# A change to a kernel

A Trainium2 kernel in Tile for eight cores. Each change is traced through the code before it is run; then its result is given, and at the end why.

## The inputs

From the reference program:

~~~python
kernel_name = 'mk_adj_resnorm_d2_adj_r2_54c998'
~~~

The reference program's inputs, by name, type and shape, before any split over the cores:

~~~text
x: bfloat16 [8, 2048, 128]
adj: bfloat16 [8, 2048, 2048]
L0_gnn_W: bfloat16 [128, 128]
L0_gnn_a: bfloat16 [128, 1]
L0_gnn_ln_g: bfloat16 [128]
L0_gnn_ln_b: bfloat16 [128]
L0_gnn_W1: bfloat16 [128, 128]
L0_gnn_b1: bfloat16 [128]
L0_gnn_W2: bfloat16 [128, 128]
L0_gnn_b2: bfloat16 [128]
L0_gnn_W3: bfloat16 [128, 128]
L0_gnn_b3: bfloat16 [128]
L1_gnn_W_proj: bfloat16 [128, 128]
L1_gnn_a_w: bfloat16 [1, 65]
L1_gnn_bias: bfloat16 [128]
~~~

## The kernel

This version passes the check below.

~~~python
import concourse.bass as bass
from concourse import mybir
from concourse.bass import MemoryType
from concourse.masks import make_identity
BF = mybir.dt.bfloat16
F32 = mybir.dt.float32
A = mybir.AluOpType
AF = mybir.ActivationFunctionType
AX = mybir.AxisListType
N = 2048
F = 128
NT = 16
H = 4
CT = 8
EPS = 1e-5
def input_shard_spec():
    b = ("core_a", "core_b", "hbm")
    return {"x": (b, None, None), "adj": (b, None, None)}
def kernel(tc, ins, outs):
    nc = tc.nc
    V, S, G, T = nc.vector, nc.scalar, nc.gpsimd, nc.tensor
    x = ins["x"][0]
    adj = ins["adj"][0]
    out = outs[0]
    nc.scalar.preload_act_table_set("natural_log_exp_and_others")
    import contextlib
    from collections import deque
    ET = mybir.EngineType
    with contextlib.ExitStack() as st:
        const = st.enter_context(tc.tile_pool(name="const", bufs=1))
        zp = st.enter_context(tc.tile_pool(name="zp", bufs=1, space=MemoryType.PSUM))
        ap_ = st.enter_context(tc.tile_pool(name="ap", bufs=1, space=MemoryType.PSUM))
        strm = st.enter_context(tc.tile_pool(name="strm", bufs=2))
        pc0 = st.enter_context(tc.tile_pool(name="pc0", bufs=1))
        wk = st.enter_context(tc.tile_pool(name="wk", bufs=1))
        dram = st.enter_context(tc.tile_pool(name="dram", bufs=1, space=MemoryType.DRAM))
        l0cm = tc.tile_pool(name="l0", bufs=1)
        l0 = l0cm.__enter__()
        def zt(k, shape, dt):
            return zp.tile(shape, dt, name=f"z{k}", tag=f"z{k}")
        def acct(shape, dt):
            return ap_.tile(shape, dt, name="acc", tag="acc")
        ms = tc.manual_schedule(engines={ET.PE, ET.Activation, ET.DVE, ET.Pool, ET.SP})
        st.enter_context(ms)
        def load(name, ap, shape, pool=const, eng=nc.scalar):
            t = pool.tile(shape, BF, name=name)
            eng.dma_start(out=t[:], in_=ap)
            return t
        aw = ins["L1_gnn_a_w"]
        xs = l0.tile([128, NT, F], BF, name="xs")
        blk = l0.tile([128, NT, 64], BF, name="blk")
        xsrc = x.rearrange("(t p) f -> p t f", p=128)
        nc.sync.dma_start(out=xs[:, 0:8], in_=xsrc[:, 0:8])
        W_ = load("W_", ins["L0_gnn_W"][:, :], [128, 128], l0)
        a_ = load("a_", ins["L0_gnn_a"][:, :], [128, 1], l0)
        weh = load("weh", aw[0, 64:65].partition_broadcast(128), [128, 1], l0)
        for hf in range(2):
            src = bass.AP(adj.tensor, adj.offset + hf * (64 * N + 64), [[N, 64], [128 * N + 128, NT], [1, 64]])
            nc.sync.dma_start(out=blk[64 * hf:64 * hf + 64], in_=src)
        nc.sync.dma_start(out=xs[:, 8:16], in_=xsrc[:, 8:16])
        ads = {}
        def adload(i):
            ads[i] = strm.tile([128, N], BF, name="ad", tag="ad", bufs=2)
            nc.sync.dma_start(out=ads[i][:], in_=adj[i * 128:(i + 1) * 128, :])
        adload(0)
        W1 = load("W1", ins["L0_gnn_W1"][:, :], [128, 128], l0)
        W2 = load("W2", ins["L0_gnn_W2"][:, :], [128, 128], l0)
        W3 = load("W3", ins["L0_gnn_W3"][:, :], [128, 128], l0)
        adload(1)
        idt = const.tile([128, 128], BF, name="idt")
        make_identity(nc, idt[:])
        Wp = load("Wp", ins["L1_gnn_W_proj"][:, :], [128, 128], l0, nc.gpsimd)
        wlr = l0.tile([128, 2], BF, name="wlr")
        for k in range(2):
            nc.gpsimd.dma_start(out=wlr[:, k:k + 1], in_=bass.AP(aw[0, 0:64].tensor, aw[0, 0:64].offset + 32 * k, [[0, 4], [1, 32], [1, 1]]))
        b1h = load("b1h", ins["L0_gnn_b1"][:].unsqueeze(1), [128, 1], l0, nc.gpsimd)
        b2h = load("b2h", ins["L0_gnn_b2"][:].unsqueeze(1), [128, 1], l0, nc.gpsimd)
        b3r = load("b3r", ins["L0_gnn_b3"][:].unsqueeze(0), [1, 128], l0, nc.gpsimd)
        lnb = load("lnb", ins["L0_gnn_ln_b"][:].partition_broadcast(128), [128, 128], l0, nc.gpsimd)
        lng = load("lng", ins["L0_gnn_ln_g"][:].partition_broadcast(128), [128, 128], l0, nc.gpsimd)
        bia = load("bia", ins["L1_gnn_bias"][:].partition_broadcast(128), [128, 128], const, nc.gpsimd)
        LR = l0.tile([128, 8], BF, name="LR")
        V.memset(LR[:], 0.0)
        ones1 = const.tile([1, 128], BF, name="ones1")
        V.memset(ones1[:], 1.0)
        zero = const.tile([128, 264], BF, name="zero")
        V.memset(zero[:], 0.0)
        epsc = const.tile([128, 1], F32, name="epsc")
        V.memset(epsc[:], EPS)
        w08 = const.tile([128, 1], F32, name="w08")
        w02 = const.tile([128, 1], F32, name="w02")
        wpen = const.tile([128, 1], F32, name="wpen")
        HT = 8
        Pbs = [l0.tile([128, HT, 128], BF, name=f"Pb{k}") for k in range(2)]
        V.memset(Pbs[0][:], 0.0)
        V.memset(Pbs[1][:], 0.0)
        warm = zt(0, [128, 1024], F32)
        for k in range(24):
            T.matmul(warm[:, (k % 2) * 512:(k % 2) * 512 + 264], zero[:, 0:128], zero[:], start=True, stop=True)
        x1 = const.tile([128, NT, F], BF, name="x1")
        g = const.tile([128, NT, H, 33], BF, name="g")
        g2 = const.tile([128, NT, H, 33], BF, name="g2")
        cc = const.tile([128, NT, H], F32, name="cc")
        ncc = const.tile([128, NT, H], F32, name="ncc")
        el = const.tile([128, NT, H], BF, name="el")
        U = [pc0.tile([128, N], BF, name=f"U{i}") for i in range(CT)]
        AT = [None, None]
        AT[0] = pc0.tile([128, NT, 1024], BF, name="AT0")
        def prep_u(i, k):
            q = slice(k * 1024, k * 1024 + 1024)
            S.activation(U[i][:, q], ads[i][:, q], AF.Exp, scale=w08[:, 0:1])
        adm = {}
        def prep_m(i):
            pen = strm.tile([128, N], BF, name="pen", tag="pen", bufs=2)
            V.tensor_scalar(pen[:], ads[i][:], 1e-5, wpen[:, 0:1], A.is_le, A.mult)
            nc.gpsimd.dma_start(out=pen[:], in_=adj[i * 128:(i + 1) * 128, :], accum_op=A.add)
            adm[i] = pen
        pts = {}
        def prep_t(i, k):
            pts[i] = zt(k, [128, NT, 128], BF)
            for j in range(NT):
                T.transpose(pts[i][:, j, :], adm[i][:, j * 128:(j + 1) * 128], idt[:])
        def prep_x(i, k):
            c, t = divmod(i, CT)
            q = slice(k * 8, k * 8 + 8)
            S.activation(AT[c][:, q, t * 128:(t + 1) * 128], pts[i][:, q, :], AF.Exp, scale=w02[:, 0:1])
        def rstd_of(mv, nt, pool, nm):
            lnv = pool.tile([128, nt], F32, name=nm + "l", tag=nm + "l")
            S.activation(lnv[:], mv[:, :, 1], AF.Ln, bias=epsc[:, 0:1])
            r = pool.tile([128, nt], F32, name=nm + "r", tag=nm + "r")
            S.activation(r[:], lnv[:], AF.Exp, scale=-0.5)
            return r
        b1 = const.tile([128, 1], F32, name="b1")
        b2 = const.tile([128, 1], F32, name="b2")
        WT = l0.tile([128, 128], BF, name="WT")
        WpT = l0.tile([128, 128], BF, name="WpT")
        sm = l0.tile([128, 16], BF, name="sm")
        xb = l0.tile([128, NT, F], BF, name="xb")
        def setup_a():
            V.tensor_scalar(w08[:], weh[:], 0.8, None, A.mult)
            V.tensor_scalar(w02[:], weh[:], 0.2, None, A.mult)
            V.tensor_scalar(wpen[:], weh[:], -1e36, None, A.mult)
            wT_ps = zt(2, [128, 128], BF)
            T.transpose(wT_ps[:], W_[:], idt[:])
            V.tensor_copy(WT[:], wT_ps[:])
            sm_ps = zt(2, [128, 16], F32)
            T.matmul(sm_ps[:, 0:1], WT[:], a_[:], start=True, stop=True)
            V.tensor_copy(sm[:, 0:1], sm_ps[:, 0:1])
        def setup_b():
            V.tensor_copy(b1[:], b1h[:])
            V.tensor_copy(b2[:], b2h[:])
            for h in range(H):
                q = slice(32 * h, 32 * h + 32)
                V.tensor_copy(LR[q, h:h + 5:4], wlr[q, :])
            wpT_ps = acct([128, 128], BF)
            T.transpose(wpT_ps[:], Wp[:], idt[:])
            V.tensor_copy(WpT[:], wpT_ps[:])
            sm_ps = acct([128, 16], F32)
            T.matmul(sm_ps[:, 1:9], Wp[:], LR[:], start=True, stop=True)
            V.tensor_copy(sm[:, 1:9], sm_ps[:, 1:9])
        def l0_half(hv):
            t0 = hv * HT
            ts = slice(t0, t0 + HT)
            def lt(shape, dt, nm):
                return l0.tile(shape, dt, name=f"{nm}_{hv}")
            xT_ps = zt(hv, [128, HT, 128], BF)
            for t in range(HT):
                T.transpose(xT_ps[:, t, :], xs[:, t0 + t, :], idt[:])
            xT = lt([128, HT, 128], BF, "xT")
            V.tensor_copy(xT[:], xT_ps[:])
            yield
            e_ps = acct([128, 1024], F32)
            for t in range(HT):
                T.matmul(e_ps[:, t:t + 1], xT[:, t, :], sm[:, 0:1], start=True, stop=True)
            e = lt([128, HT], F32, "e")
            e0 = lt([128, HT], F32, "e0")
            V.tensor_copy(e0[:], e_ps[:, 0:HT])
            V.scalar_tensor_tensor(e[:], e0[:], 0.2, e0[:], A.mult, A.max)
            wh_ps = zt(hv, [128, HT, 128], F32)
            for t in range(HT):
                T.matmul(wh_ps[:, t, :], xT[:, t, :], W_[:], start=True, stop=True)
            Wh = lt([128, HT, 128], BF, "Wh")
            S.activation(Wh[:], wh_ps[:], AF.Copy)
            yield
            lg = lt([128, HT, 64], F32, "lg")
            V.tensor_tensor(lg[:], blk[:, ts, :], e[:].unsqueeze(2).to_broadcast([128, HT, 64]), A.mult)
            mx = lt([128, HT], F32, "mx")
            V.tensor_reduce(mx[:], lg[:], AX.X, A.max)
            V.tensor_tensor(lg[:], lg[:], mx[:].unsqueeze(2).to_broadcast([128, HT, 64]), A.subtract)
            pe = lt([128, HT, 64], BF, "pe")
            S.activation(pe[:], lg[:], AF.Exp)
            yield
            sme = lt([128, HT], F32, "sme")
            V.tensor_reduce(sme[:], pe[:], AX.X, A.add)
            rs = lt([128, HT], F32, "rs")
            V.reciprocal(rs[:], sme[:])
            Pb = Pbs[hv]
            for hf in range(2):
                q = slice(64 * hf, 64 * hf + 64)
                V.tensor_tensor(Pb[q, :, q], pe[q], rs[q].unsqueeze(2).to_broadcast([64, HT, 64]), A.mult)
            PT_ps = zt(hv, [128, HT, 128], BF)
            for t in range(HT):
                T.transpose(PT_ps[:, t, :], Pb[:, t, :], idt[:])
            yield
            PT = lt([128, HT, 128], BF, "PT")
            V.tensor_copy(PT[:], PT_ps[:])
            oT_ps = zt(hv, [128, HT, 128], F32)
            for t in range(HT):
                T.matmul(oT_ps[:, t, :], Wh[:, t, :], PT[:, t, :], start=True, stop=True)
            oT = lt([128, 1024], BF, "oT")
            S.activation(oT[:], oT_ps[:].rearrange("p a b -> p (a b)"), AF.Copy)
            yield
            prev = oT
            for nm, W, b in (("y1", W1, b1), ("y2", W2, b2)):
                yp = zt(hv, [128, 1024], F32)
                for k in range(2):
                    T.matmul(yp[:, k * 512:(k + 1) * 512], W[:], prev[:, k * 512:(k + 1) * 512], start=True, stop=True)
                y = lt([128, 1024], BF, nm)
                S.activation(y[:], yp[:], AF.Identity, bias=b[:, 0:1])
                yield
                y01 = l0.tile([128, 1024], BF, name="y01", tag="y01", bufs=2)
                V.tensor_scalar(y01[:], y[:], 0.01, None, A.mult)
                V.tensor_tensor(y[:], y[:], y01[:], A.max)
                prev = y
            zz = zt(hv, [128, HT, 128], F32)
            for t in range(HT):
                T.matmul(zz[:, t, :], PT[:, t, :], Wh[:, t, :], start=True, stop=False)
                T.matmul(zz[:, t, :], ones1[:], b3r[:], start=False, stop=False)
                T.matmul(zz[:, t, :], prev[:, t * 128:(t + 1) * 128], W3[:], start=False, stop=True)
            yield
            st6 = lt([128, HT, 6], F32, "st6")
            mv = lt([128, HT, 2], F32, "mv")
            for t in range(HT):
                V.bn_stats(st6[:, t, :], zz[:, t, :])
            for t in range(HT):
                V.bn_aggr(mv[:, t, :], st6[:, t, :])
            r = rstd_of(mv, HT, l0, f"ra{hv}")
            yield
            zn = lt([128, HT, 128], BF, "zn")
            V.tensor_tensor(zn[:], zz[:], mv[:, :, 0].unsqueeze(2).to_broadcast([128, HT, 128]), A.subtract)
            V.tensor_tensor(zn[:], zn[:], r[:].unsqueeze(2).to_broadcast([128, HT, 128]), A.mult)
            V.tensor_tensor(zn[:], zn[:], lng[:].unsqueeze(1).to_broadcast([128, HT, 128]), A.mult)
            V.tensor_tensor(zn[:], zn[:], xb[:, ts, :], A.add)
            yield
            st6 = lt([128, HT, 6], F32, "st6b")
            mv = lt([128, HT, 2], F32, "mvb")
            for t in range(HT):
                V.bn_stats(st6[:, t, :], zn[:, t, :])
            for t in range(HT):
                V.bn_aggr(mv[:, t, :], st6[:, t, :])
            r = rstd_of(mv, HT, l0, f"rb{hv}")
            yield
            V.tensor_tensor(zn[:], zn[:], mv[:, :, 0].unsqueeze(2).to_broadcast([128, HT, 128]), A.subtract)
            V.tensor_tensor(x1[:, ts, :], zn[:], r[:].unsqueeze(2).to_broadcast([128, HT, 128]), A.mult)
            xT_ps = zt(hv, [128, HT, 128], BF)
            for t in range(HT):
                T.transpose(xT_ps[:, t, :], x1[:, t0 + t, :], idt[:])
            yield
            x1T = lt([128, HT, 128], BF, "x1T")
            V.tensor_copy(x1T[:], xT_ps[:])
            s_ps = acct([128, 1024], F32)
            for t in range(HT):
                T.matmul(s_ps[:, t * 8:t * 8 + 8], x1T[:, t, :], sm[:, 1:9], start=True, stop=True)
            sv = s_ps[:, 0:HT * 8].rearrange("p (t k) -> p t k", k=8)
            h_ps = zt(hv, [128, HT, H, 32], F32)
            for t in range(HT):
                T.matmul(h_ps[:, t].rearrange("p h d -> p (h d)"), x1T[:, t, :], WpT[:], start=True, stop=True)
            S.activation(el[:, ts, :], sv[:, :, 0:4], AF.Exp, scale=0.8)
            es = lt([128, HT, H], F32, "es")
            S.activation(es[:], sv[:, :, 4:8], AF.Exp)
            S.activation(cc[:, ts, :], sv[:, :, 4:8], AF.Exp, scale=-0.8)
            es2 = lt([128, HT, H], F32, "es2")
            S.activation(es2[:], sv[:, :, 4:8], AF.Exp, scale=0.2)
            yield
            if hv == 0:
                mkD(0, 0)
            V.tensor_scalar(ncc[:, ts, :], cc[:, ts, :], -1.0, None, A.mult)
            V.tensor_copy(g[:, ts, :, 32], es[:])
            V.tensor_copy(g2[:, ts, :, 32], es2[:])
            V.tensor_tensor(g[:, ts, :, 0:32], h_ps[:], es[:].unsqueeze(3).to_broadcast([128, HT, H, 32]), A.mult)
            V.tensor_tensor(g2[:, ts, :, 0:32], h_ps[:], es2[:].unsqueeze(3).to_broadcast([128, HT, H, 32]), A.mult)
        Ds = {}
        def mkD(c, pr, part=None):
            if part is None:
                part = range(CT)
            if (c, pr) not in Ds:
                Ds[c, pr] = wk.tile([128, CT, 2, 128], BF, name="D", tag="D", bufs=2)
            for t in part:
                pass
            V.tensor_tensor(Ds[c, pr][:], idt[:].unsqueeze(1).unsqueeze(1).to_broadcast([128, CT, 2, 128]),
                            el[:, c * CT:c * CT + CT, pr * 2:pr * 2 + 2].unsqueeze(3).to_broadcast([128, CT, 2, 128]), A.mult)
        gens = [l0_half(0), l0_half(1)]
        def L(hv):
            return lambda: next(gens[hv], None)
        def XB():
            G.tensor_tensor(xb[:], xs[:], lnb[:].unsqueeze(1).to_broadcast([128, NT, F]), A.add)
        pieces = deque()
        for i in range(CT):
            pieces.extend([("u", i, 0), ("u", i, 1), ("x", i, 0), ("x", i, 1)])
        def pp(cnt):
            def f():
                for _ in range(cnt):
                    if not pieces:
                        return
                    k, i, q = pieces.popleft()
                    if k == "u":
                        if q == 0:
                            prep_m(i)
                        else:
                            prep_t(i, 2)
                        prep_u(i, q)
                        if q == 1 and i + 2 < CT:
                            adload(i + 2)
                    else:
                        prep_x(i, q)
            return f
        a, b = L(0), L(1)
        P1, P2, P3 = pp(1), pp(2), pp(3)
        for f in (setup_a, a, P1, a, b, P1, setup_b, a, b, P1, XB, a, b, P1, a, b, P1, a, b, P1, a, b, P2, a, b,
                  P3, a, b, P3, a, b, P3, a, b, P3, a, b, P3, a, P3, b, a, P3, b, P3, a, b, b, b, b, pp(32)):
            f()
        for gn in gens:
            assert next(gn, "x") == "x"
        l0cm.__exit__(None, None, None)
        pc1 = st.enter_context(tc.tile_pool(name="pc1", bufs=1))
        U += [pc1.tile([128, N], BF, name=f"U{i}") for i in range(CT, NT)]
        AT[1] = pc1.tile([128, NT, 1024], BF, name="AT1")
        SEQ = [list("DPDA" * 4 + "PADPDA" + "PADPDA" + "DPDA"), list("DPDAPA" * 4 + "DPDA" + "DPDA")]
        def stage_units(c, pr):
            us, js, open_ = [], iter(range(NT)), {}
            for k in SEQ[c]:
                cl = "D" if k == "D" else "R"
                if cl in open_:
                    us.append((c, pr, open_.pop(cl), 1, k, cl))
                else:
                    open_[cl] = next(js)
                    us.append((c, pr, open_[cl], 0, k, cl))
            assert not open_ and len(us) == 32
            return us
        LAG = {"D": 2, "A": 3, "P": 5}
        rot = [0]
        side = deque()
        ags = {}
        def epi_steps(c):
            ag = ags[c]
            xc = x1[:, c * CT:(c + 1) * CT, :]
            y = wk.tile([128, CT, F], BF, name="y", tag="y", bufs=1)
            st6 = wk.tile([128, CT, 6], F32, name="fst", tag="fst")
            mv = wk.tile([128, CT, 2], F32, name="fmv", tag="fmv")
            V.tensor_tensor(y[:], ag[:], xc, A.add)
            yield
            V.tensor_tensor(y[:], y[:], bia[:].unsqueeze(1).to_broadcast([128, CT, F]), A.add)
            yield
            V.tensor_scalar(ag[:], y[:], 0.5, None, A.mult)
            V.tensor_tensor(y[:], y[:], ag[:], A.max)
            yield
            V.tensor_tensor(y[:], y[:], xc, A.add)
            yield
            for t in range(CT):
                V.bn_stats(st6[:, t, :], y[:, t, :])
                V.bn_aggr(mv[:, t, :], st6[:, t, :])
                if t % 2:
                    yield
            r = rstd_of(mv, CT, wk, "rf")
            yield
            o = wk.tile([128, CT, F], BF, name="o", tag="o", bufs=1)
            for t in range(CT):
                V.tensor_scalar(o[:, t, :], y[:, t, :], mv[:, t, 0:1], r[:, t:t + 1], A.subtract, A.mult)
                if t % 4 == 3:
                    yield
            sd = dram.tile([128, CT * F], BF, name=f"sd{c}")
            nc.sync.dma_start(out=sd[:], in_=o[:].rearrange("p t f -> p (t f)"))
            rv = dram.tile([8, 128, CT * F], BF, name=f"rv{c}")
            with tc.collective(replica_groups=[list(range(8))], shared_outs=[rv[:]], sems=1) as cl:
                (recv,) = cl.sems
                inc = cl.remote_dma_broadcast_einops(rv[:], sd[:], remote_sem=recv, repeat="R p f -> S R p f")
                cl.wait_inc(recv, inc, acquire=[rv[:]])
            for r8 in range(8):
                nc.sync.dma_start(
                    out=out[r8, c * 1024:(c + 1) * 1024, :].rearrange("(t p) f -> p t f", p=128),
                    in_=rv[r8].rearrange("p (t f) -> p t f", t=CT))
        def gen_side(gn):
            def f():
                if next(gn, "x") != "x":
                    side.appendleft(f)
            return f
        accs = {}
        def evac(stg):
            c, pr = stg
            acc = accs[stg]
            if pr == 0:
                ags[c] = wk.tile([128, CT, F], BF, name="ag", tag="ag", bufs=1)
            ag = ags[c]
            for b in range(2):
                av = acc[:, b, 0:264].rearrange("p (t h d) -> p t h d", t=4, h=2)
                rd = wk.tile([128, 4, 2], F32, name="rd", tag="rd", bufs=2)
                V.reciprocal(rd[:], av[:, :, :, 32])
                V.tensor_tensor(ag[:, b * 4:b * 4 + 4, pr * 64:pr * 64 + 64].rearrange("p t (h d) -> p t h d", h=2),
                                av[:, :, :, 0:32], rd[:].unsqueeze(3).to_broadcast([128, 4, 2, 32]), A.mult)
            if pr == 1:
                side.append(gen_side(epi_steps(c)))
        def agg(u):
            c, pr, j, hh, kd, E, kj = u
            stg = (c, pr)
            h = pr * 2 + hh
            if stg not in accs:
                accs[stg] = acct([128, 2, 512], F32)
                for b in range(2):
                    T.matmul(accs[stg][:, b, 0:264], zero[:, 0:128], zero[:], start=True, stop=False)
            acc = accs[stg]
            at = AT[c][:, j, :]
            if hh == 0 and kj != "D":
                for t in range(CT):
                    o = (t % 4) * 66
                    T.matmul(acc[:, t // 4, o:o + 66], at[:, t * 128:(t + 1) * 128],
                             g2[:, j, pr * 2:pr * 2 + 2, :].rearrange("p h d -> p (h d)"),
                             start=False, stop=False, skip_group_check=True)
            for t in range(CT):
                o = (t % 4) * 66 + hh * 33
                T.matmul(acc[:, t // 4, o:o + 33], E[:, t * 128:(t + 1) * 128], g[:, j, h, :],
                         start=False, stop=False, skip_group_check=True)
        def closestage(stg):
            for b in range(2):
                T.matmul(accs[stg][:, b, 0:264], zero[:, 0:128], zero[:], start=False, stop=True)
            evac(stg)
        units = []
        for c in range(2):
            for pr in range(2):
                units += stage_units(c, pr)
        total = len(units)
        left = {}
        for u in units:
            left[u[0:2]] = left.get(u[0:2], 0) + 1
        pend = []
        order = [(c, pr) for c in range(2) for pr in range(2)]
        cur = 0
        hold = -1
        laterTT = []
        prepq = deque()
        for i in range(CT, NT):
            prepq.extend([("u", i, 0), ("u", i, 1), ("x", i, 0)])
        n = 0
        adload(CT)
        adload(CT + 1)
        while n < total or pend or side or cur < 4:
            if n < total:
                c, pr, j, hh, kd, kj = units[n]
                h = pr * 2 + hh
                if (c, pr) not in Ds:
                    mkD(c, pr)
                z = zt(rot[0] % 3, [128, 1024], F32)
                rot[0] += 1
                for t in range(CT):
                    T.matmul(z[:, t * 128:(t + 1) * 128], U[c * CT + t][:, j * 128:(j + 1) * 128],
                             Ds[c, pr][:, t, hh, :], start=True, stop=True)
                E = wk.tile([128, 1024], BF, name="E", tag="E", bufs=7)
                at = AT[c][:, j, :]
                if kd == "D":
                    V.scalar_tensor_tensor(E[:], z[:], cc[:, j, h:h + 1], at, A.max, A.mult)
                else:
                    R = wk.tile([128, 1024], BF, name="R", tag="R", bufs=4)
                    S.activation(R[:], z[:], AF.Relu, bias=ncc[:, j, h:h + 1])
                    if kd == "P":
                        G.tensor_tensor(E[:], R[:], at, A.mult)
                    else:
                        laterTT.append((n + 1, E, R, at))
                pend.append((n + LAG[kd], (c, pr, j, hh, kd, E, kj)))
                while c == 0 and prepq and (25 - len(prepq)) * 5 <= (n - 2) * 2:
                    k, i, q = prepq.popleft()
                    if k == "u":
                        if q == 0:
                            prep_m(i)
                        prep_u(i, q)
                        if q == 1 and i + 2 < NT:
                            adload(i + 2)
                    else:
                        prep_t(i, rot[0] % 3)
                        rot[0] += 1
                        prep_x(i, 0)
                        prep_x(i, 1)
                if c == 0 and n == 30:
                    mkD(0, 1)
                if c == 0 and n == 60:
                    mkD(1, 0)
            for e in [e for e in laterTT if e[0] <= n]:
                V.tensor_tensor(e[1][:], e[2][:], e[3], A.mult)
                laterTT.remove(e)
            if side:
                side.popleft()()
            if n >= hold and cur < 4:
                due = [p for p in pend if p[0] <= n and p[1][0:2] == order[cur]]
                due.sort(key=lambda p: p[0])
                for p in due:
                    agg(p[1])
                    pend.remove(p)
                    left[order[cur]] -= 1
                if left[order[cur]] == 0:
                    closestage(order[cur])
                    cur += 1
                    hold = n + 2
            n += 1
~~~

## The check

Each version is built for the chip and then run in the instruction-level simulator with its race detector on. The run must end, and the outputs must be finite and agree with the reference within bounds. A version can fail by a data race, a semaphore race, a deadlock, NaN or inf, wrong values, a read of memory that it has not written, or a refusal by the build. The simulator fills memory that was never written with NaN and refuses most reads of bytes that still belong to an earlier tile. Tile gives a tile its slot at its first write; tiles of one tag take their slots in the order in which the code first writes them, while other ready work may be reordered; a deadlock over slots is found when the kernel is built. The race detector takes semaphore waits and drains, with what follows from them, as order. Queue order serves between TensorE's matmuls and transposes, except in the row-tile case below; on another engine it does not order a compute instruction's write after an earlier compute instruction's read, whatever the distance. It also counts as data races, when nothing orders them, two engines on one PSUM bank and 32-partition quadrant, reads included; two matmuls from different row tiles of one tiling mode into one bank and quadrant; and two Pool instructions in which different Q7 cores both read or both write the same 16 partitions, the cores being counted from each operand's start partition. A wait on an engine's compute instruction covers its earlier compute instructions. Most reads of SBUF or PSUM bytes last written under another tensor's name are refused, padding included.

## Change 1, to the kernel above

~~~diff
--- before.py
+++ after.py
@@ -40,8 +40,6 @@
             return zp.tile(shape, dt, name=f"z{k}", tag=f"z{k}")
         def acct(shape, dt):
             return ap_.tile(shape, dt, name="acc", tag="acc")
-        ms = tc.manual_schedule(engines={ET.PE, ET.Activation, ET.DVE, ET.Pool, ET.SP})
-        st.enter_context(ms)
         def load(name, ap, shape, pool=const, eng=nc.scalar):
             t = pool.tile(shape, BF, name=name)
             eng.dma_start(out=t[:], in_=ap)
@@ -250,8 +248,8 @@
                 V.bn_aggr(mv[:, t, :], st6[:, t, :])
             r = rstd_of(mv, HT, l0, f"rb{hv}")
             yield
-            V.tensor_tensor(zn[:], zn[:], mv[:, :, 0].unsqueeze(2).to_broadcast([128, HT, 128]), A.subtract)
-            V.tensor_tensor(x1[:, ts, :], zn[:], r[:].unsqueeze(2).to_broadcast([128, HT, 128]), A.mult)
+            for t in range(HT):
+                V.tensor_scalar(x1[:, t0 + t, :], zn[:, t, :], mv[:, t, 0:1], r[:, t:t + 1], A.subtract, A.mult)
             xT_ps = zt(hv, [128, HT, 128], BF)
             for t in range(HT):
                 T.transpose(xT_ps[:, t, :], x1[:, t0 + t, :], idt[:])
@@ -294,33 +292,22 @@
             return lambda: next(gens[hv], None)
         def XB():
             G.tensor_tensor(xb[:], xs[:], lnb[:].unsqueeze(1).to_broadcast([128, NT, F]), A.add)
-        pieces = deque()
+        setup_a()
+        setup_b()
+        XB()
+        for _ in gens[0]:
+            pass
+        for _ in gens[1]:
+            pass
         for i in range(CT):
-            pieces.extend([("u", i, 0), ("u", i, 1), ("x", i, 0), ("x", i, 1)])
-        def pp(cnt):
-            def f():
-                for _ in range(cnt):
-                    if not pieces:
-                        return
-                    k, i, q = pieces.popleft()
-                    if k == "u":
-                        if q == 0:
-                            prep_m(i)
-                        else:
-                            prep_t(i, 2)
-                        prep_u(i, q)
-                        if q == 1 and i + 2 < CT:
-                            adload(i + 2)
-                    else:
-                        prep_x(i, q)
-            return f
-        a, b = L(0), L(1)
-        P1, P2, P3 = pp(1), pp(2), pp(3)
-        for f in (setup_a, a, P1, a, b, P1, setup_b, a, b, P1, XB, a, b, P1, a, b, P1, a, b, P1, a, b, P2, a, b,
-                  P3, a, b, P3, a, b, P3, a, b, P3, a, b, P3, a, P3, b, a, P3, b, P3, a, b, b, b, b, pp(32)):
-            f()
-        for gn in gens:
-            assert next(gn, "x") == "x"
+            prep_m(i)
+            prep_u(i, 0)
+            prep_u(i, 1)
+            if i + 2 < CT:
+                adload(i + 2)
+            prep_t(i, 2)
+            prep_x(i, 0)
+            prep_x(i, 1)
         l0cm.__exit__(None, None, None)
         pc1 = st.enter_context(tc.tile_pool(name="pc1", bufs=1))
         U += [pc1.tile([128, N], BF, name=f"U{i}") for i in range(CT, NT)]
@@ -440,6 +427,7 @@
         for i in range(CT, NT):
             prepq.extend([("u", i, 0), ("u", i, 1), ("x", i, 0)])
         n = 0
+        st.enter_context(tc.manual_schedule(engines={ET.PE, ET.Activation, ET.DVE, ET.Pool, ET.SP}))
         adload(CT)
         adload(CT + 1)
         while n < total or pend or side or cur < 4:
~~~

### Trace

1. The diff, hunk by hunk.
 - Hunk 1 removes `tc.manual_schedule(...)` from the head. The loads, setup, layer 0 and first-half preparation are no longer under it.
 - Hunk 2 replaces two broadcast `V.tensor_tensor` instructions, the first in place on `zn`, by eight `V.tensor_scalar` into `x1[:, t0 + t, :]`, with pointer scalars `mv[:, t, 0:1]` and `r[:, t:t + 1]`.
 - Hunk 3 drops `pieces`, `pp` and the interleaved call list. The order is now `setup_a`, `setup_b`, `XB`, all of half 0, all of half 1, then eight preparation trips. It touches tags z0, z1, z2, acc, ad, pen, y01 and D.
 - Hunk 4 enters `manual_schedule` just before `adload(CT)`.

2. New operands. `zn` is [128, 8, 128] bf16, so `zn[:, t, :]` is [128, 128]. `mv` is [128, 8, 2] F32 and `r` is [128, 8] F32, so both scalars are [128, 1] F32 in SBUF starting at partition 0. The Trainium skill's scalar-operand rule wants two pointer scalars of one dtype, and both are F32. Everything starts in quadrant 0. The result is (zn - mean) * r, the same formula with one rounding to bf16 fewer.

3. Coverage of `x1`. For hv=0, t=0, 3 and 7 write rows 0, 3 and 7. For hv=1, with `t0` = 8, they write 8, 11 and 15. All sixteen rows are written, each half's eight before that half's transposes of `x1[:, t0 + t, :]`. `zn` now keeps its un-normalised value, and nothing reads it afterwards. `mv` and `r` here are the second pair, "mvb" and `rb{hv}`, rebound before the yield. This closes.

4. Is any name used before its writer? `setup_a` writes `w08`, `w02`, `wpen`, `WT` and `sm[:, 0:1]`. `setup_b` writes `b1`, `b2`, `LR`, `WpT` and `sm[:, 1:9]`. `XB` writes all of `xb`. Half 0 reads `sm[:, 0:1]` in its second segment, `b1` later, `xb` before the second normalisation and `sm[:, 1:9]` near the end. All writers now stand earlier. `LR` is memset to 0 before its column writes. `deque` is still imported for `side` and `prepq`. `L` remains but is unused, and no deleted name is read later.

5. Does `mkD(0, 0)` run before its data exists? It is called when hv is 0, after `el[:, ts, :]` with `ts` = 0:8. It reads `el[:, 0:8, 0:2]`, exactly those rows. `Ds` and `mkD` are bound before the generators are advanced. Half 1 is not needed. The for loops run each generator to its end, including the writes of `ncc`, `g` and `g2` after the last yield.

6. PSUM slots. z0, z1, z2 and acc each have one slot of at most 4096 bytes per partition: 1024 F32, or 16*128 bf16. That is two banks each and eight in all, unchanged. The acc sequence is now `wpT_ps`, `sm_ps`, `e_ps` and `s_ps` of half 0, then `e_ps` and `s_ps` of half 1. Each has its last reader in code before the next first write: `s_ps` of half 0 is last read by the `es2` activation, and `e_ps` of half 1 comes later. In z0, `warm` precedes `xT_ps`, and `h_ps` is read by the `g` and `g2` products before the main loop takes z0.

7. First trips of the preparation. At i=0, `prep_m(0)` and both `prep_u` read `ads[0]`, then `adload(2)` takes its slot. `prep_t(0, 2)` fills z2, and two `prep_x` read both halves of it. At i=1 the new z2 tile follows those reads. pen 2 follows `prep_t(0)`, the last reader of pen 0.

8. Middle and last trips. i=5 loads ad 7, while i=6 and 7 load nothing. `adload(8)` and `adload(9)` take the slots of ads 6 and 7, whose last readers stand above. Every `AT[0]` and `U[0..7]` column is written: t=i gives columns i*128 to i*128+127, with q covering j 0:8 and 8:16.

9. Can free scheduling find a slot cycle? Take the earliest instruction in code not yet placed. Its operands have earlier writers. The tile whose slot it wants has only earlier accessors, by steps 6 to 8. First writes of one tag follow code order, so a later tile of that tag cannot have taken the slot. y01 has two slots, and each tile dies at the following max. `pc1` opens after `l0` closes, and all `l0` accessors stand earlier. D holds (0,0) and then (0,1), and (1,0) comes at n=60 as before. Code order is itself a way through, so no cycle appears, also across the late entry of `manual_schedule`.

10. Can a reordered matmul lose accumulation bits? In `zz`, each t issues a `start=True` matmul, then two with `start=False`. t=0 to 3 share one 2 KiB bank. The third needs `prev`, which waits on DVE, while t=1's first needs only `PT` and `Wh`. If t=1's start overtook t=0's third, the bank's bits would clear and t=0's third would overwrite, by the Trainium skill's PSUM page. The question is whether the order survives without the manual schedule. Tile tracks dependencies by bank, and two TensorE accesses in one bank of a tensor get queue order. That keeps t=0's third ahead of t=1's start. The skill says MATMULs start and complete in program order once queued. The scheduler's handling of this NoSync case is not printed in the kernel, so some risk stays.

11. Other start flags. `wh_ps`, `oT_ps`, `h_ps`, `s_ps` and `yp` are single matmuls with start and stop both true. A start clears bits and not data, so their order is harmless. The open accumulation in `accs`, with one seed start per bank, lies wholly after the new `manual_schedule` entry.

12. Races. Semaphores in the freed region come from access history: the pen write by DVE, the accumulating Pool DMA over it, then PE transposes form read and write dependencies on one tile. The `Pbs` memsets precede the diagonal writes on the same bytes. `XB` is the only new neighbour on Pool and spans partitions 0 to 127 from start 0, so cores match. `T` accesses span the full array, except `ones1` with K=1, which also starts at partition 0, so row tiles do not differ. The collective and its semaphore stay in the manual region.

13. Space. No tile is added or enlarged, and pools open in the same order, so no sum is needed. The context entered last on `st` is left first, before `pc1` and the PSUM pools, which nests properly.

14. Weighing. Data flow, slots and operands close. The riskiest place is the `zz` accumulation under free scheduling, closed by bank-level ordering between TensorE instructions of one tile. If that failed, the result on the chip would be wrong values. The forecast is that the version passes, with slower preparation.

Verdict before the run: it passes the check (chance of passing: 80 in 100).

### Result

The version passed the check.

## Why change 1 passed

A near version read memory that it had not written, or went out of bounds:

~~~text
concourse.bass_interp.WorkerFailure: Worker process crashed during simulation: 1 (exit code 1), 2 (exit code 1), 3 (exit code 1), 4 (exit code 1), 5 (exit code 1), 6 (exit code 1), 7 (exit code 1), 8 (exit code 1)
Worker 1 raised RuntimeError: Attempt to read data for sbuf tensor b1_217 (id: 49) accessed memory that's uninitialized
(The other workers' errors are in this exception's `raised`, and on stderr.)
~~~

From that version to this one:

~~~diff
--- before.py
+++ after.py
@@ -294,8 +294,8 @@
             G.tensor_tensor(xb[:], xs[:], lnb[:].unsqueeze(1).to_broadcast([128, NT, F]), A.add)
         setup_a()
+        setup_b()
+        XB()
         for _ in gens[0]:
             pass
-        setup_b()
-        XB()
         for _ in gens[1]:
             pass
~~~

The easiest place to break is the order of setup and layer 0. A half's generator runs `S.activation(y[:], yp[:], AF.Identity, bias=b[:, 0:1])` with `b1`, later `b2`. It also reads `xb`, then `sm[:, 1:9]` and `WpT`. Their writers are `V.tensor_copy(b1[:], b1h[:])` and the rest of `setup_b`, plus `XB`. Tile derives dependencies from the order in which the code issues accesses, so a writer issued after a read cannot supply that read.

The near version ran `for _ in gens[0]` to its end before `setup_b()` and `XB()`. Its simulator message names tensor `b1_217` as uninitialized memory: half 0's `bias` read preceded the only write of `b1`. This version issues `setup_b()` and `XB()` before that loop, so each read follows its writer. The rule comes from the check (never-written memory is refused), and the message confirms it.

The earlier kernel was protected by its call list: `setup_b` stood after only two calls of `a`, and `XB` after three, both ahead of the `y1` activation.

Without the early `manual_schedule`, the `zz` groups, four to a bank, still need their matmul order. The run gave correct values, which agrees with queue order inside one bank. The simulator pass leaves the chip unsettled.

The trace in hindsight. Step 4 decided it: it lists what `setup_a`, `setup_b` and `XB` write, places each before half 0's reads, and closes exactly the fault of the near version. The recounts hold: eight banks from four two-bank tags, rows 0 to 15 of `x1`, four `zz` groups in a 2 KiB bank, and ad 7 loaded at i=5. Step 10 left open how the free scheduler treats accumulating matmuls in one bank; it leaned on Tile's described ordering, as that scheduler's code is not printed. The run settles that doubt for this build in the simulator only; the slot-cycle question of step 9 is settled by the build, where a deadlock over slots is found.

To carry over. When an interleaved call list is flattened into whole generator runs, list every tile that each generator reads and check that its setup call is issued before the generator first reads it, since Tile tracks dependencies from the order of the code.
